# A change to a kernel

A Trainium2 kernel in raw Bass for eight cores. Each change is traced through the code before it is run; then its result is given, and at the end why.

## The inputs

From the reference program:

~~~python
kernel_name = 'mk_prb_d1_jaxref_1024_67bb10'
def setup_inputs(seed: int = 0):
    np.random.seed(seed)
    _w = jnp.asarray
    def _L0_attn_setup():
        import jax, jax.numpy as jnp
        import numpy as np
        DIM = 1024
        HEADS = 16
        HEAD_DIM = 64
        WINDOW = 64
        key = jax.random.key(seed)
        ks = jax.random.split(key, 9)
        s = lambda fan_in: 1.0 / np.sqrt(fan_in)
        x = jax.random.normal(ks[0], (2, 2048, DIM), dtype=jnp.float32)
        W1 = jax.random.uniform(ks[1], (DIM, DIM), jnp.float32, -s(DIM), s(DIM))
        b1 = jax.random.uniform(ks[2], (DIM,), jnp.float32, -s(DIM), s(DIM))
        W2 = jax.random.uniform(ks[3], (DIM, DIM), jnp.float32, -s(DIM), s(DIM))
        b2 = jax.random.uniform(ks[4], (DIM,), jnp.float32, -s(DIM), s(DIM))
        Wg = jax.random.uniform(ks[5], (3 * HEADS * HEAD_DIM, DIM), jnp.float32, -s(DIM), s(DIM))
        bg = jax.random.uniform(ks[6], (3 * HEADS * HEAD_DIM,), jnp.float32, -s(DIM), s(DIM))
        Wo = jax.random.uniform(ks[7], (DIM, HEADS * HEAD_DIM), jnp.float32, -s(HEADS * HEAD_DIM), s(HEADS * HEAD_DIM))
        bo = jax.random.uniform(ks[8], (DIM,), jnp.float32, -s(HEADS * HEAD_DIM), s(HEADS * HEAD_DIM))
        return {'x': x, 'W1': W1, 'b1': b1, 'W2': W2, 'b2': b2, 'Wg': Wg, 'bg': bg, 'Wo': Wo, 'bo': bo}
    _L0_attn_in = _L0_attn_setup()
    def _L0_ffn_setup():
        import jax, jax.numpy as jnp
        import numpy as np
        B, S, D, E, H, K = (4, 2048, 1024, 8, 4096, 2)
        EPS = 1e-06
        def _ln(x, scale, bias):
            m = jnp.mean(x, axis=-1, keepdims=True)
            v = jnp.mean(jnp.square(x - m), axis=-1, keepdims=True)
            return (x - m) * jax.lax.rsqrt(v + EPS) * scale + bias
        key = jax.random.key(seed)
        ks = jax.random.split(key, 4)
        s1 = 1.0 / np.sqrt(D)
        s2 = 1.0 / np.sqrt(H)
        return {'x': jax.random.normal(ks[0], (B, S, D), jnp.float32), 'router_ln_scale': jnp.ones((D,), jnp.float32), 'router_ln_bias': jnp.zeros((D,), jnp.float32), 'router_w': jax.random.normal(ks[1], (E, D), jnp.float32) * s1, 'router_b': jnp.zeros((E,), jnp.float32), 'expert_ln_scale': jnp.ones((E, D), jnp.float32), 'expert_ln_bias': jnp.zeros((E, D), jnp.float32), 'w1': jax.random.normal(ks[2], (E, H, D), jnp.float32) * s1, 'b1': jnp.zeros((E, H), jnp.float32), 'w2': jax.random.normal(ks[3], (E, D, H), jnp.float32) * s2, 'b2': jnp.zeros((E, D), jnp.float32)}
    _L0_ffn_in = _L0_ffn_setup()
    _d = {
        "L0_attn_x": _L0_attn_in["x"],
        "L0_attn_W1": _L0_attn_in["W1"],
        "L0_attn_b1": _L0_attn_in["b1"],
        "L0_attn_W2": _L0_attn_in["W2"],
        "L0_attn_b2": _L0_attn_in["b2"],
        "L0_attn_Wg": _L0_attn_in["Wg"],
        "L0_attn_bg": _L0_attn_in["bg"],
        "L0_attn_Wo": _L0_attn_in["Wo"],
        "L0_attn_bo": _L0_attn_in["bo"],
        "L0_ffn_router_ln_scale": _L0_ffn_in["router_ln_scale"],
        "L0_ffn_router_ln_bias": _L0_ffn_in["router_ln_bias"],
        "L0_ffn_router_w": _L0_ffn_in["router_w"],
        "L0_ffn_router_b": _L0_ffn_in["router_b"],
        "L0_ffn_expert_ln_scale": _L0_ffn_in["expert_ln_scale"],
        "L0_ffn_expert_ln_bias": _L0_ffn_in["expert_ln_bias"],
        "L0_ffn_w1": _L0_ffn_in["w1"],
        "L0_ffn_b1": _L0_ffn_in["b1"],
        "L0_ffn_w2": _L0_ffn_in["w2"],
        "L0_ffn_b2": _L0_ffn_in["b2"],
    }
    _x0 = _d["L0_attn_x"]
    _d["L0_attn_x"] = jax.random.normal(jax.random.fold_in(jax.random.key(seed), 1), (8, 4096, 1024), dtype=_x0.dtype)
    del _x0
    return _d
~~~

## The kernel

This version passes the check below. Parts that the changes do not touch are left out, as marked.

~~~python
import itertools
import numpy as np
import ml_dtypes
import concourse.bass as bass
import concourse.mybir as mybir
from concourse.bass_utils import run_bass_kernel_spmd
F32 = mybir.dt.float32
BF16 = mybir.dt.bfloat16
I32 = mybir.dt.int32
AF = mybir.ActivationFunctionType
ALU = mybir.AluOpType
AX = mybir.AxisListType
D = 1024
T = 4096
NE = 8
HID = 4096
DC = D // 128
TT = T // 128
NPAIR = 8
IB = T // 512
NBB = T // 512
BLK = 256
NPAIRB, NSING = 32, 7
NUNIT = 2 * NPAIRB + NSING
NSLOT = NUNIT * 128
SEQ = [u for j in range(NPAIRB) for u in [(2 * j, 2 * j + 1)] + ([(2 * NPAIRB + j // 4,)] if j % 4 == 3 and j // 4 < NSING else [])]
NBLK = len(SEQ)
UPTO = [0] + list(itertools.accumulate(len(u) for u in SEQ))
PARITY = [sum(len(SEQ[a]) for a in range(b % 2, b + 1, 2)) for b in range(NBLK)]
NCNT = T // 128
FAR = 16384
SKIP = 1 << 20
CROWS = 8
NCONV = 8
CASTS = NE * 512 // CROWS
def steps_of(ib):
    d = 4 * ib
    side = [(d + 1, 0, 64, 448, (0, 128))]
    if d + 4 < TT:
        side.append((d + 4, 448, 448, 64, (0, 64)))
    diagonal = [[(d, 0, 0, 512, (64, 64))], side, [(d + 2, 0, 192, 320, (0, 128)), (d + 3, 320, 320, 192, (0, 128))]]
    out = [[(J, 0, 0, 512, None)] for J in range(d)]
    for place, step in zip((2, 4, 6) if ib == 1 else (2, 5, 8), diagonal):
        out.insert(place, step)
    return out
LEN = [len(steps_of(ib)) for ib in range(IB)]
PER = sum(LEN)
NSTEP = NPAIR * PER
LAG = 3
RING = 4
EVAC = 2
NGRP = 24
def all_steps():
    out = []
    for pr in range(NPAIR):
        for ib in range(IB):
            for i, pieces in enumerate(steps_of(ib)):
                out.append((pr, ib, i, i == LEN[ib] - 1, pieces))
    return out
NS_QK, NS_V, NS_EDGE = 216, 66, 1300
WO_FROM = 24
def filler():
# ... lines 63 to 65 left out
    for pr in range(NPAIR):
        last = pr == NPAIR - 1
        if last:
            cost, ends = [NS_QK] * (16 + 9 * 2 * (TT - 4)), [8, 16] + [16 + 9 * (i + 1) for i in range(2 * (TT - 4))]
        edges = [sum(LEN[:ib]) + LAG for ib in range(IB)]
        first, until = (WO_FROM, PER + LAG) if last else (LAG, PER - 4)
        edge = 0 if last else NS_EDGE
        rate = (sum(cost) - edge * len(edges)) / (until - first)
        budget, used, unit = 0.0, 0.0, 0
        for k in range(PER + (LAG if last else 0)):
            if first <= k < until:
                budget += rate
            if k in edges:
                budget += edge
            if k == until - 1:
                budget = float(sum(cost))
            begun = unit
            while unit < len(cost) and used + cost[unit] <= budget + 1e-6:
                used += cost[unit]
                unit += 1
            plan.append(unit - begun)
            done.append(NGRP * (pr + 1) + sum(e <= unit for e in ends))
        assert unit == len(cost)
    return plan, done
def expert_order():
    n = NBLK * 4
    order = [("first", 0)]
    for k in range(1, n):
        order += [("first", k), ("second", k - 1)]
    return order + [("second", n - 1)]
C_PRI, C_E, C_THR, C_CNT = 0, NE, 2 * NE, 3 * NE
C_BLK = C_CNT + NCNT
C_P = C_BLK + NBLK * NE
C_TOK = C_P + 1
C_Q = C_TOK + TT
C_END = C_Q + 4
def _const_f32():
    c = np.zeros((128, C_END), np.float32)
    p = np.arange(128)
    c[:, C_PRI:C_PRI + NE] = NE - np.arange(NE)
    c[:, C_E:C_E + NE] = np.arange(NE)
    c[:, C_THR:C_THR + 8] = [256 * NPAIRB + 128 * o for o in range(NSING)] + [FAR]
    c[:, C_CNT:C_CNT + NCNT] = 128 * np.arange(NCNT)
    c[:, C_BLK:C_BLK + NBLK * NE] = np.repeat([u[0] // 2 if len(u) == 2 else 4 * (u[0] - 2 * NPAIRB + 1) for u in SEQ], NE)
    c[:, C_P] = p
    c[:, C_TOK:C_TOK + TT] = np.arange(TT) * 128 + p[:, None]
    c[:, C_Q:C_Q + 4] = np.arange(4) * 128 + p[:, None]
    return c
def _const_bf16():
    k = np.arange(128)
    return np.concatenate([np.eye(128), (k[:, None] < k[None, :]), np.ones((128, 128))], 1).astype(ml_dtypes.bfloat16)
def build_nc():
    nc = bass.Bass("TRN2", target_bir_lowering=False)
    def dram(name, shape, dtype, kind):
        return nc.dram_tensor(name, shape, dtype, kind=kind).ap()
    x_h = dram("x", [T, D], F32, "ExternalInput")
    w1ta_h = dram("w1t_a", [D, D], F32, "ExternalInput")
    w2ta_h = dram("w2t_a", [D, D], F32, "ExternalInput")
    wgt_h = dram("wgt", [D, 3 * D], F32, "ExternalInput")
    wot_h = dram("wot", [D, D], F32, "ExternalInput")
# ... lines 126 to 133 left out
    nrm_h = dram("nrm_hbm", [T, D], BF16, "Internal")
    wbf_h = dram("wbf_hbm", [NE * 4 * 128, 16384], BF16, "Internal")
    slot_h = dram("slot_hbm", [NSLOT, 2], F32, "Internal")
    cbf_h = nc.inline_tensor(_const_bf16(), "const_bf16").ap()
    cf_h = nc.inline_tensor(_const_f32(), "const_f32").ap()
    sem = nc.alloc_semaphore
    s_cbf, s_cf, s_pp, s_rb, s_bgr = sem("s_cbf"), sem("s_cf"), sem("s_pp"), sem("s_rb"), sem("s_bgr")
# ... lines 141 to 146 left out
    s_yst = [sem("s_yst0"), sem("s_yst1")]
    s_conv = [sem(f"s_conv{i}") for i in range(NCONV)]
    s_dve, s_act, s_pool = sem("s_dve"), sem("s_act"), sem("s_pool")
    s_const, s_stat, s_rstd, s_xn, s_nrm = sem("s_const"), sem("s_stat"), sem("s_rstd"), sem("s_xn"), sem("s_nrm")
    s_tr, s_xev, s_rmm = sem("s_tr"), sem("s_xev"), sem("s_rmm")
    s_rws, s_brw, s_cb, s_cbs = sem("s_rws"), sem("s_brw"), sem("s_cb"), sem("s_cbs")
    s_mm1, s_a1, s_mm2, s_a2 = sem("s_mm1"), sem("s_a1"), sem("s_mm2"), sem("s_a2")
    s_lgt, s_hot, s_pfx, s_gap, s_gexp, s_pay, s_widx = (
        sem("s_lgt"), sem("s_hot"), sem("s_pfx"), sem("s_gap"), sem("s_gexp"), sem("s_pay"), sem("s_widx"))
    s_fill, s_fillst, s_scat, s_lists = sem("s_fill"), sem("s_fillst"), sem("s_scat"), sem("s_lists")
    s_onesv, s_grp, s_gev = sem("s_onesv"), sem("s_grp"), sem("s_gev")
    s_S, s_ex, s_mk, s_av = sem("s_S"), sem("s_ex"), sem("s_mk"), sem("s_av")
    s_U, s_un = sem("s_U"), sem("s_un")
    s_w = [sem(f"s_w{q}") for q in range(4)]
    s_xg = [sem("s_xg0"), sem("s_xg1")]
    s_ep = [sem(f"s_ep{i}") for i in range(4)]
    s_b2 = [sem("s_b20"), sem("s_b21")]
    s_yg, s_ysc = [sem("s_yg0"), sem("s_yg1")], [sem("s_ysc0"), sem("s_ysc1")]
    s_xtr, s_xe, s_m1, s_h, s_m2 = sem("s_xtr"), sem("s_xe"), sem("s_m1"), sem("s_h"), sem("s_m2")
    s_accb, s_acc = sem("s_accb"), sem("s_acc")
    top = [16512]
    def sb(name, shape, dtype):
        n = int(np.prod(shape[1:])) * (2 if dtype == BF16 else 4)
        t = nc.alloc_sbuf_tensor_at(name, shape, dtype, offset=top[0])
        top[0] += (n + 31) // 32 * 32
        return t
    cbf = sb("cbf", [128, 384], BF16)
    ident, upper, ones = cbf[:, 0:128], cbf[:, 128:256], cbf[:, 256:384]
    bgr = sb("bgr", [128, 24], F32)
    bgv = sb("bgv", [128, 8], BF16)
    widx = sb("widx", [128, NBLK, 4], I32)
    eidx = sb("eidx", [128, NBLK], I32)
    bidx = sb("bidx", [128, NBLK], I32)
    lists = sb("lists", [128, NUNIT, 2], F32)
    sloti = sb("sloti", [128, 2, TT], I32)
    pay = sb("pay", [128, 2, TT, 2], F32)
    fill = lists
    region0 = top[0]
    a2T = sb("a2T", [128, DC, T], BF16)
    region1 = top[0]
    w1ta = sb("w1ta", [128, DC, D], BF16)
    w2ta = sb("w2ta", [128, DC, D], BF16)
    a1bf = sb("a1bf", [128, DC, 512], BF16)
    xnst = sb("xnst", [128, 2, DC, 512], BF16)
    cf = sb("cf", [128, C_END], F32)
    pp = sb("pp", [128, 96], F32)
    b1a, b2a = pp[:, 0:8], pp[:, 8:16]
    rlns, rlnb, rwt = pp[:, 16:24], pp[:, 24:32], pp[:, 32:96]
    st = sb("st", [128, 4, 2, 6], F32)
    mv = sb("mv", [128, 4, 2], F32)
# ... lines 197 to 225 left out
    qT, kT, vaug = (qT0, qT1), (kT0, kT1), (vaug0, vaug1)
    top[0] = region2
    lg = sb("lg", [128, TT, NE], F32)
    rt = [sb(f"rt{i}", [128, TT, NE], F32) for i in range(4)]
    hot1 = sb("hot1", [128, TT, NE], F32)
    hot2 = sb("hot2", [128, TT, NE], F32)
    hotb = sb("hotb", [128, TT, NE], BF16)
    rm = sb("rm", [128, TT, 8], F32)
    ne = sb("ne", [128, 16, NE], F32)
    sg = sb("sg", [128, 16, 8], F32)
    cmpn = sb("cmpn", [128, NE, NCNT], F32)
    cmpf = sb("cmpf", [128, 8, 8], F32)
    cmps = sb("cmps", [128, 2 * TT, 8], F32)
    dlt = sb("dlt", [128, 9], F32)
    cmpb = sb("cmpb", [128, NBLK, NE], F32)
    eb = sb("eb", [128, NBLK], F32)
    same = sb("same", [128, NBLK], F32)
    widf = sb("widf", [128, NBLK, 4], F32)
    slotf = sb("slotf", [128, 2, TT], F32)
    assert top[0] <= region2 + 16384
    top[0] = region2 + 12288 + 16384
    wot_sb = sb("wot_sb", [128, DC, D], BF16)
    xr = sb("xr", [128, 2, D], F32)
    yt = sb("yt", [128, 2, D], F32)
    cvec2 = sb("cvec2", [1, D], BF16)
    bo_sb = yt[0:1, 0, :]
    assert top[0] <= region3
    top[0] = region0
    wq = [sb(f"wq{q}", [128, 16384], BF16) for q in range(4)]
    xg = sb("xg", [128, 2, 2, D], BF16)
    xeT = sb("xeT", [128, 2, DC, BLK], BF16)
    b2s = sb("b2s", [128, 2, D], F32)
    epar = sb("epar", [128, 4, 48], F32)
    assert top[0] <= region2 + 12288 + 16384
    top[0] = region2 + 12288 + 16384
    acc = sb("acc", [128, 2, 2, D], F32)
    top[0] = region3
    hT = sb("hT", [128, 2, 8, BLK], BF16)
    bank = nc.alloc_psum_tensor("bank", [128, 8, 512], F32)
    def bank_bf(b):
        return bank[:, b, :].bitcast(BF16)
# ... lines 267 to 270 left out
    order = expert_order()
    gate = lists[:, :, 1:2]
    def token(c):
        return bass.IndirectOffsetOnAxis(ap=lists[:, c, 0:1].bitcast(I32), axis=0)
    def sync_program(sy):
        sy.dma_start(pp[:], pp_h[:]).then_inc(s_pp, 16)
        for bb in range(2):
            sy.dma_start(xb[:, bb, :, :], x_h[bb * 512:(bb + 1) * 512, :].rearrange(
                "(t p) d -> p t d", p=128)).then_inc(s_x[bb], 16)
            if bb == 0:
                sy.dma_start(cbf[:], cbf_h[:]).then_inc(s_cbf, 16)
                sy.dma_start(bgr[:], bg_h[:]).then_inc(s_bgr, 16)
                sy.dma_start(cf[:], cf_h[:]).then_inc(s_cf, 16)
                sy.dma_start(rbb[:], rb_h.broadcast_to([128, NE])).then_inc(s_rb, 16)
        for bb in range(NBB):
            par = bb % 2
# ... lines 287 to 295 left out
        sy.wait_ge(s_fill, 1)
        sy.dma_start(slot_h.rearrange("(p c) k -> p c k", p=128), fill[:]).then_inc(s_fillst, 16)
        sy.wait_ge(s_scat, 16 * 2 * TT)
        sy.dma_start(lists[:], slot_h.rearrange("(c p) k -> p c k", p=128)).then_inc(s_lists, 16)
        sy.wait_ge(s_av, PER * (NPAIR - 1))
        sy.wait_ge(s_grp, NGRP * NPAIR)
        for t in range(2):
            sy.dma_start(xr[:, t, :], x_h[t * 128:(t + 1) * 128, :]).then_inc(s_xr[t], 16)
        for t in range(TT):
            par = t % 2
            sy.wait_ge(s_gev, NGRP * NPAIR + 2 + 2 * (t + 1))
            if t >= 2:
                sy.wait_ge(s_yst[par], 16 * (t // 2))
            sy.dma_start(y_h[t * 128:(t + 1) * 128, :], yt[:, par, :]).then_inc(s_yst[par], 16)
            if t + 2 < TT:
                sy.wait_ge(s_xr[par], 16 * (t // 2 + 1))
                sy.dma_start(xr[:, par, :], x_h[(t + 2) * 128:(t + 3) * 128, :]).then_inc(s_xr[par], 16)
        sy.wait_ge(s_yst[0], 16 * TT // 2)
        sy.wait_ge(s_yst[1], 16 * TT // 2)
    def gpsimd_program(g):
        n_pool = 0
        last_token, last_row = g.to_reg(T - 1), g.to_reg(NE * 512 - 1)
        def step(ins):
            nonlocal n_pool
            n_pool += 1
            ins.then_inc(s_pool, 1)
            g.wait_ge(s_pool, n_pool)
        def convert(i):
            if i >= NCONV:
                g.wait_ge(s_conv[i % NCONV], 16 * (i // NCONV))
            rows = slice(i * CROWS, (i + 1) * CROWS)
            g.dma_start(wbf_h[rows, :].rearrange("r (k n) -> (r k) n", n=1024),
                        wexp_h[rows, :].rearrange("r (k n) -> (r k) n", n=1024)).then_inc(s_conv[i % NCONV], 16)
        for half in range(2):
            cols = slice(half * 512, (half + 1) * 512)
            g.dma_start(w1ta[:, :, cols], w1ta_h[:, cols].rearrange("(c p) j -> p c j", p=128)).then_inc(s_mlpw1[half], 16)
        def projection_weights(pr, si):
            if pr:
                g.wait_ge(s_wg[si], 16 * pr)
            col = si * D + pr * 128
            g.dma_start(wgs[:, si, :, :], wgt_h[:, col:col + 128].rearrange(
                "(c p) n -> p c n", p=128)).then_inc(s_wg[si], 16)
        step(g.memset(mhalf[:], -0.5))
        n_conv = 0
        for bb in range(NBB):
            par = bb % 2
# ... lines 342 to 345 left out
            if bb >= 2:
                g.wait_ge(s_nrm, bb - 1)
            step(g.tensor_scalar(a, var, 1e-5, None, ALU.add))
            step(g.tensor_tensor(rs1, a, half, ALU.pow))
            step(g.tensor_tensor(a, var, rs1, ALU.mult))
            step(g.tensor_tensor(a, a, rs1, ALU.mult))
            step(g.tensor_scalar(a, a, 1e-6, None, ALU.add))
            step(g.tensor_tensor(rs2, a, half, ALU.pow))
            g.tensor_tensor(rr, rs1, rs2, ALU.mult).then_inc(s_rstd, 1)
            if bb == 0:
                g.dma_start(w2ta[:], w2ta_h.rearrange("(c p) j -> p c j", p=128)).then_inc(s_mlpw2, 16)
            if bb == 2:
                for si in range(3):
                    projection_weights(0, si)
            if bb >= 4:
                for _ in range(64 // CROWS):
                    convert(n_conv)
                    n_conv += 1
        n_scat = 0
        for pr in range(1, NPAIR):
            for si in range(3):
                g.wait_ge(s_grp, NGRP * (pr - 1) + 8 * (si + 1))
                projection_weights(pr, si)
                for i in range((3 if si or pr % 2 else 2) * 64 // CROWS):
                    convert(n_conv)
                    n_conv += 1
                    if i % (64 // CROWS) == 64 // CROWS - 1 and pr == 2 and n_scat < 2 * TT:
                        if n_scat == 0:
                            g.wait_ge(s_fillst, 16)
                            g.wait_ge(s_pay, 1)
                        for _ in range(8):
                            j, t = divmod(n_scat, TT)
                            n_scat += 1
                            g.indirect_dma_start(
                                out=slot_h[:],
                                out_offset=bass.IndirectOffsetOnAxis(ap=sloti[:, j, t:t + 1], axis=0),
                                in_=pay[:, j, t, :], in_offset=None).then_inc(s_scat, 16)
        g.wait_ge(s_S, PER * (NPAIR - 1))
        g.dma_start(wot_sb[:], wot_h.rearrange("(c p) d -> p c d", p=128)).then_inc(s_wot, 16)
        g.wait_ge(s_av, PER * (NPAIR - 1))
        g.dma_start(bo_sb, bo_h[:]).then_inc(s_bo, 16)
        for i in range(NCONV):
            g.wait_ge(s_conv[i], 16 * len(range(i, CASTS, NCONV)))
        g.wait_ge(s_lists, 16)
        g.wait_ge(s_widx, 1)
        def weights(b, q):
            if b:
                g.wait_ge(s_m2, 4 * (b - 1) + q + 1)
                g.wait_ge(s_w[q], 16 * b)
            g.indirect_dma_start(
                out=wq[q][:], out_offset=None, in_=wexp_h[:],
                in_offset=bass.IndirectOffsetOnAxis(ap=widx[:, b, q:q + 1], axis=0),
                bounds_check=last_row, oob_is_err=False).then_inc(s_w[q], 16)
        def rows_in(b):
            if b >= 2:
                g.wait_ge(s_xtr, 2 * (b - 1))
                g.wait_ge(s_xg[b % 2], 16 * PARITY[b - 2])
            for ts, unit in enumerate(SEQ[b]):
                g.indirect_dma_start(
                    out=xg[:, b % 2, ts, :], out_offset=None, in_=nrm_h[:], in_offset=token(unit),
                    bounds_check=last_token, oob_is_err=False).then_inc(s_xg[b % 2], 16)
            if b >= 4:
                g.wait_ge(s_h, 32 * (b - 3))
                g.wait_ge(s_ep[b % 4], 16 * (b // 4))
            g.indirect_dma_start(
                out=epar[:, b % 4, :], out_offset=None, in_=ep_h[:],
                in_offset=bass.IndirectOffsetOnAxis(ap=eidx[:, b:b + 1], axis=0)).then_inc(s_ep[b % 4], 16)
        def bias_in(b):
            if b >= 2:
                g.wait_ge(s_accb, UPTO[b - 1])
                g.wait_ge(s_b2[b % 2], 16 * (b // 2))
            g.indirect_dma_start(
                out=b2s[:, b % 2, :], out_offset=None, in_=b2f_h[:],
                in_offset=bass.IndirectOffsetOnAxis(ap=bidx[:, b:b + 1], axis=0)).then_inc(s_b2[b % 2], 16)
        def sums_in(b):
            for ts, unit in enumerate(SEQ[b]):
                g.indirect_dma_start(
                    out=acc[:, b % 2, ts, :], out_offset=None, in_=y_h[:], in_offset=token(unit),
                    bounds_check=last_token, oob_is_err=False).then_inc(s_yg[b % 2], 16)
        def sums_out(b):
            g.wait_ge(s_acc, 2 * UPTO[b + 1])
            for ts, unit in enumerate(SEQ[b]):
                g.indirect_dma_start(
                    out=y_h[:], out_offset=token(unit), in_=acc[:, b % 2, ts, :], in_offset=None,
                    bounds_check=last_token, oob_is_err=False).then_inc(s_ysc[b % 2], 16)
            g.wait_ge(s_ysc[b % 2], 16 * PARITY[b])
        g.wait_ge(s_grp, NGRP * NPAIR)
        weights(0, 0)
        weights(0, 1)
        g.wait_ge(s_av, NSTEP)
        rows_in(0)
        rows_in(1)
        bias_in(0)
        g.wait_ge(s_grp, n_groups)
        weights(0, 2)
        weights(0, 3)
        g.wait_ge(s_yst[0], 16 * TT // 2)
        g.wait_ge(s_yst[1], 16 * TT // 2)
        sums_in(0)
        for b in range(NBLK):
            if b + 1 < NBLK:
                bias_in(b + 1)
                for q in range(4):
                    weights(b + 1, q)
                    if q == 1 and b + 2 < NBLK:
                        rows_in(b + 2)
            sums_out(b)
            if b + 1 < NBLK:
                sums_in(b + 1)
    def tensor_program(t):
        t.wait_ge(s_brw, 1)
        t.matmul(bank[:, 7, 256:264], ones_f[:], brs[:], start=True, stop=True).then_inc(s_cb, 1)
        t.wait_ge(s_cbf, 16)
        def turn(bb):
            for i in range(4):
                tt = bb * 4 + i
                t.wait_ge(s_xn, tt + 1)
                if tt >= 2:
                    t.wait_ge(s_xev, tt - 1)
                for c in range(DC):
                    ins = t.transpose(bank_bf(tt % 2)[:, c * 128:(c + 1) * 128],
                                      xnbf[:, i, c * 128:(c + 1) * 128], ident)
                ins.then_inc(s_tr, 1)
# ... lines 469 to 479 left out
        for bb in range(NBB):
            for jc in range(DC):
                if bb == 0 and jc % 4 == 0:
                    t.wait_ge(s_mlpw1[jc // 4], 16)
                if bb == NBB - 1 and jc == 2:
                    t.wait_ge(s_xev, TT)
                    t.wait_ge(s_hot, 1)
# ... lines 487 to 510 left out
        def projection(pr):
            for i in range(NGRP):
                n = NGRP * pr + i
                si, g = divmod(i, 8)
                b = 6 + n % 2
                if g == 0:
                    t.wait_ge(s_wg[si], 16 * (pr + 1))
                if n >= 2:
                    t.wait_ge(s_gev, n - 1)
# ... lines 520 to 535 left out
        def output_projection():
# ... lines 537 to 546 left out
            for tt in range(TT):
                for dch in range(2):
# ... lines 549 to 556 left out
                    t.matmul(bank[:, b, :], ones[0:1, :], cvec2[0:1, dch * 512:(dch + 1) * 512],
                             start=False, stop=True).then_inc(s_grp, 1)
                    yield
        def scores(k):
            pr, ib, i, _, pieces = steps[k]
            if i == 0 and ib == 0:
                t.wait_ge(s_gev, NGRP * pr + 16)
            if k >= 2:
# ... lines 565 to 572 left out
        def values(k):
# ... lines 574 to 584 left out
            for h in range(2):
                for j, (J, c0, q0, n, _) in enumerate(pieces):
                    ins = t.matmul(bank[:, 4 + h, q0:q0 + n], vaug[pr % 2][:, J, h * 64:h * 64 + 128],
                                   pbuf[:, k % RING, h, c0:c0 + n], start=(i == 0),
                                   stop=(last and j == len(pieces) - 1))
            ins.then_inc(s_av, 1)
        t.wait_ge(s_hot, 1)
        for _ in projection(0):
            pass
        t.wait_ge(s_widx, 1)
        for k in range(NSTEP + LAG):
            if k < NSTEP:
                if k % PER == 0:
                    pr = k // PER
                    between = projection(pr + 1) if pr + 1 < NPAIR else output_projection()
                scores(k)
            for _ in range(plan[k]):
# ... lines 602 to 605 left out
        def turn_tokens(b, half):
            if b or half:
                t.wait_ge(s_xe, 2 * b + half)
            t.wait_ge(s_xg[b % 2], 16 * PARITY[b])
            for c in range(4):
                for ts in range(len(SEQ[b])):
                    kc = 4 * half + c
                    ins = t.transpose(bank_bf(3)[:, c * 256 + ts * 128:c * 256 + ts * 128 + 128],
                                      xg[:, b % 2, ts, kc * 128:(kc + 1) * 128], ident)
            ins.then_inc(s_xtr, 1)
        for _ in range(9 * 2 * 2):
            next(between)
        turn_tokens(0, 0)
        for _ in range(9 * 2):
            next(between)
        turn_tokens(0, 1)
        for _ in between:
            pass
        t.wait_ge(s_U, NPAIR * IB)
        t.wait_ge(s_gev, n_groups)
        for which, k in order:
            b, q = divmod(k, 4)
            nu = len(SEQ[b])
            if which == "first":
                t.wait_ge(s_w[q], 16 * (b + 1))
                if q == 0:
                    t.wait_ge(s_xe, 2 * (b + 1))
                for js in range(8):
                    m = (k * 8 + js) // 2
                    if js % 2 == 0 and m >= 3:
                        t.wait_ge(s_h, 2 * m - 4)
                    for kc in range(DC):
                        ins = t.matmul(bank[:, m % 3, (js % 2) * BLK:(js % 2) * BLK + 128 * nu],
                                       wq[q][:, kc * 1024 + js * 128:kc * 1024 + js * 128 + 128],
                                       xeT[:, b % 2, kc, 0:128 * nu], start=(kc == 0), stop=(kc == DC - 1))
                    ins.then_inc(s_m1, 1)
                if q in (1, 2) and b + 1 < NBLK:
                    turn_tokens(b + 1, q - 1)
            else:
                t.wait_ge(s_h, 8 * (k + 1))
                for ts in range(nu):
                    if q == 0 and b:
                        t.wait_ge(s_acc, 2 * UPTO[b - 1] + 2 * min(ts + 1, len(SEQ[b - 1])))
                    for js in range(8):
                        for dch in range(2):
                            ins = t.matmul(bank[:, 4 + 2 * ts + dch, :], hT[:, k % 2, js, ts * 128:(ts + 1) * 128],
                                           wq[q][:, 8192 + js * 1024 + dch * 512:8192 + js * 1024 + (dch + 1) * 512],
                                           start=(q == 0 and js == 0), stop=(q == 3 and js == 7))
                ins.then_inc(s_m2, 1)
    def scalar_program(sc):
        for bb in range(NBB):
            for jc in range(DC):
                if bb == 0 and jc == 0:
                    sc.wait_ge(s_pp, 16)
                sc.wait_ge(s_mm1, bb * DC + jc + 1)
                if jc == 0 and bb:
                    sc.wait_ge(s_mm2, DC * bb)
                sc.activation(a1bf[:, jc, :], bank[:, 2 + jc % 2, :], AF.Silu, bias=b1a[:, jc:jc + 1]).then_inc(s_a1, 1)
# ... lines 664 to 670 left out
        for k in range(NSTEP):
            n = sum(p[3] for p in steps[k][4])
            sc.wait_ge(s_S, k + 1)
            if k >= RING:
# ... lines 675 to 678 left out
        sc.wait_ge(s_un, NPAIR * IB)
        for k in range(4 * NBLK):
            b, q = divmod(k, 4)
            n_tok = 128 * len(SEQ[b])
            if q == 0:
                sc.wait_ge(s_ep[b % 4], 16 * (b // 4 + 1))
            for js in range(8):
                n = k * 8 + js
                if js % 2 == 0:
                    sc.wait_ge(s_m1, n + 2)
                if js == 0 and k >= 2:
                    sc.wait_ge(s_m2, k - 1)
                sc.activation(hT[:, k % 2, js, 0:n_tok], bank[:, (n // 2) % 3, (js % 2) * BLK:(js % 2) * BLK + n_tok],
                              AF.Gelu, bias=epar[:, b % 4, q * 8 + js:q * 8 + js + 1]).then_inc(s_h, 1)
    def vector_program(v):
        done = 0
        def step(ins):
            nonlocal done
            done += 1
            ins.then_inc(s_dve, 1)
            v.wait_ge(s_dve, done)
        v.memset(ones_f[:], 1.0)
        v.wait_ge(s_pp, 16)
        rw = rwt.rearrange("p (c e) -> p c e", e=NE)
        v.tensor_tensor(rws[:], rw, rlns.unsqueeze(2).broadcast_to([128, DC, NE]), ALU.mult).then_inc(s_rws, 1)
        step(v.tensor_tensor(brw[:], rw, rlnb.unsqueeze(2).broadcast_to([128, DC, NE]), ALU.mult))
        v.reduce_sum(brs[:].unsqueeze(2), brw[:].rearrange("p c e -> p e c"), axis=AX.X).then_inc(s_brw, 1)
        def statistics(bb):
            v.wait_ge(s_x[bb % 2], 16 * (bb // 2 + 1))
            for i in range(4):
                for h in range(2):
                    ins = v.bn_stats(st[:, i, h, :], xb[:, bb % 2, i, h * 512:(h + 1) * 512])
            step(ins)
            for i in range(4):
                ins = v.bn_aggr(mv[:, i, :], st[:, i, :, :].rearrange("p h s -> p (h s)"))
            ins.then_inc(s_stat, 1)
# ... lines 715 to 729 left out
        def columns(bb):
            for i in range(4):
                tt = bb * 4 + i
                v.wait_ge(s_tr, tt + 1)
                if i == 0 and bb >= 2:
                    v.wait_ge(s_mm1, DC * (bb - 1))
                    v.wait_ge(s_rmm, 4 * (bb - 1))
                v.tensor_copy(xnst[:, bb % 2, :, i * 128:(i + 1) * 128],
                              bank_bf(tt % 2).rearrange("p (c t) -> p c t", c=DC)).then_inc(s_xev, 1)
# ... lines 739 to 757 left out
        def first_of_the_largest(src, hot, col):
            step(v.reduce_max(rm[:, :, col:col + 1], src[:], axis=AX.X))
            step(v.tensor_tensor(rt[0][:], src[:], rm[:, :, col:col + 1].broadcast_to(all3), ALU.is_equal))
            step(v.tensor_tensor(rt[0][:], rt[0][:], pri, ALU.mult))
            step(v.reduce_max(rm[:, :, 2:3], rt[0][:], axis=AX.X))
            step(v.tensor_tensor(hot[:], rt[0][:], rm[:, :, 2:3].broadcast_to(all3), ALU.is_equal))
# ... lines 764 to 772 left out
        whole = bank[:, 0, 256:512].rearrange("p (t e) -> p t e", e=NE)
# ... lines 774 to 783 left out
        def running(dst, op, a, b):
            w = dst.shape[-1]
            chain = (dst, a, b, dst)
            for i, d in enumerate((1, 2, 4)):
                v.tensor_copy(chain[i + 1][:, 0:d], chain[i][:, 0:d])
                step(v.tensor_tensor(chain[i + 1][:, d:w], chain[i][:, d:w], chain[i][:, 0:w - d], op))
# ... lines 790 to 802 left out
        step(v.tensor_tensor(first_p, upto, prs, ALU.subtract))
        v.tensor_scalar(near, first_p, 256.0, None, ALU.mult)
        v.tensor_scalar(limit, prs, 256.0, None, ALU.mult)
        step(v.tensor_scalar(far, place, 128.0, float(FAR), ALU.mult, ALU.add))
        step(v.scalar_tensor_tensor(far, upto, -256.0, far, ALU.mult, ALU.add))
        n7 = NSING
# ... lines 809 to 815 left out
        step(v.tensor_tensor(rank, rank, free, ALU.subtract))
        step(v.tensor_tensor(cmpf[:, 0:n7, 0:n7], rank.unsqueeze(1).broadcast_to([128, n7, n7]),
                             iota[:, 0:n7].unsqueeze(2).broadcast_to([128, n7, n7]), ALU.is_equal))
        step(v.tensor_tensor(cmpf[:, 0:n7, 0:n7], cmpf[:, 0:n7, 0:n7],
                             where.unsqueeze(1).broadcast_to([128, n7, n7]), ALU.mult))
        v.memset(dlt[:, 0:1], 0.0)
        v.memset(dlt[:, 8:9], float((256 * NPAIRB - FAR) // 128))
        step(v.reduce_sum(moved.unsqueeze(2), cmpf[:, 0:n7, 0:n7], axis=AX.X))
        step(v.tensor_tensor(dlt[:, 1:8], moved, iota[:, 0:n7], ALU.subtract))
        step(v.tensor_tensor(sg[:, 10, :], dlt[:, 1:9], dlt[:, 0:8], ALU.subtract))
        step(v.tensor_scalar(sg[:, 11, :], sg[:, 10, :], 128.0, None, ALU.mult))
        step(v.tensor_tensor(rt[2][:], total[:], inside, ALU.add))
        step(v.tensor_tensor(rt[2][:], rt[2][:], whole, ALU.subtract))
        step(v.tensor_tensor(rt[3][:], rt[2][:], limit.unsqueeze(1).broadcast_to(all3), ALU.is_ge))
        step(v.tensor_tensor(rt[3][:], rt[3][:], far.unsqueeze(1).broadcast_to(all3), ALU.mult))
        step(v.tensor_tensor(rt[2][:], rt[2][:], near.unsqueeze(1).broadcast_to(all3), ALU.add))
        step(v.tensor_tensor(rt[2][:], rt[2][:], rt[3][:], ALU.add))
        for j, hot in enumerate((hot1, hot2)):
            step(v.tensor_tensor(rt[3][:], rt[2][:], hot[:], ALU.mult))
            step(v.reduce_sum(slotf[:, j, :].unsqueeze(2), rt[3][:], axis=AX.X))
        every = [128, 2 * TT, 8]
        slots = slotf[:].rearrange("p j t -> p (j t)")
        step(v.tensor_tensor(cmps[:], slots.unsqueeze(2).broadcast_to(every),
                             cf[:, C_THR:C_THR + 8].unsqueeze(1).broadcast_to(every), ALU.is_ge))
        step(v.tensor_tensor(cmps[:], cmps[:], sg[:, 11, :].unsqueeze(1).broadcast_to(every), ALU.mult))
        step(v.reduce_sum(lg[:, 0:8, :].rearrange("p t e -> p (t e)").unsqueeze(2), cmps[:], axis=AX.X))
        step(v.tensor_tensor(slots, slots, lg[:, 0:8, :].rearrange("p t e -> p (t e)"), ALU.add))
        step(v.tensor_copy(sloti[:], slotf[:]))
        step(v.tensor_tensor(cmpb[:], cf[:, C_BLK:C_BLK + NBLK * NE].rearrange("p (b e) -> p b e", e=NE),
                             upto.unsqueeze(1).broadcast_to([128, NBLK, NE]), ALU.is_ge))
        step(v.reduce_sum(eb[:].unsqueeze(2), cmpb[:], axis=AX.X))
        step(v.tensor_scalar(eb[:], eb[:], float(NE - 1), None, ALU.min))
        v.tensor_scalar(tmp, upto, 2.0, None, ALU.mult)
        step(v.tensor_scalar(gone, rank, float(2 * NPAIRB), None, ALU.add))
        step(v.tensor_tensor(cmpf[:, 0:n7, :], gone.unsqueeze(2).broadcast_to([128, n7, NE]),
                             tmp.unsqueeze(1).broadcast_to([128, n7, NE]), ALU.is_ge))
        step(v.reduce_sum(who.unsqueeze(2), cmpf[:, 0:n7, :], axis=AX.X))
        step(v.scalar_tensor_tensor(gone, who, float(NE) - 0.5, free, ALU.is_lt, ALU.mult))
        v.tensor_tensor(who, who, gone, ALU.mult)
        v.tensor_tensor(taken, taken, iota[:, 0:n7], ALU.mult)
        step(v.tensor_tensor(free, free, gone, ALU.subtract))
        step(v.tensor_tensor(who, who, later, ALU.add))
        step(v.tensor_tensor(who, who, taken, ALU.add))
        single = eb[:, 0:5 * n7].rearrange("p (s k) -> p s k", k=5)[:, :, 4]
        step(v.tensor_tensor(single, single, free, ALU.mult))
        step(v.tensor_tensor(single, single, who, ALU.add))
        v.memset(same[:, 0:1], 0.0)
        step(v.tensor_tensor(same[:, 1:NBLK], eb[:, 1:NBLK], eb[:, 0:NBLK - 1], ALU.is_equal))
        v.tensor_copy(bidx[:], eb[:])
        v.tensor_scalar(eidx[:], eb[:], 128.0, cf[:, C_P:C_P + 1], ALU.mult, ALU.add)
        step(v.scalar_tensor_tensor(widf[:], eb[:].unsqueeze(2).broadcast_to([128, NBLK, 4]), 512.0,
                                    cf[:, C_Q:C_Q + 4].unsqueeze(1).broadcast_to([128, NBLK, 4]), ALU.mult, ALU.add))
        step(v.scalar_tensor_tensor(widf[:], same[:].unsqueeze(2).broadcast_to([128, NBLK, 4]), float(SKIP),
                                    widf[:], ALU.mult, ALU.add))
        v.tensor_copy(widx[:], widf[:]).then_inc(s_widx, 1)
        v.wait_ge(s_nst[0], 16 * NBB // 2)
        v.wait_ge(s_nst[1], 16 * NBB // 2)
        v.wait_ge(s_tr, TT)
        v.memset(vaug0[:, :, 64:128], 1.0).then_inc(s_onesv, 1)
        def projected(n):
            pr, i = divmod(n, NGRP)
            b = 6 + n % 2
            v.wait_ge(s_grp, n + 1)
            if pr < NPAIR:
                si, g = divmod(i, 8)
                if pr >= 2 and g == 0:
                    v.wait_ge(s_S, PER * (pr - 1))
                    v.wait_ge(s_av, PER * (pr - 1))
                if si < 2:
                    dst = (qT, kT)[si][pr % 2]
                    v.tensor_scalar(dst[:, g * 512:(g + 1) * 512], bank[:, b, :], bgr[:, si * 8 + pr:si * 8 + pr + 1],
                                    None, ALU.add).then_inc(s_gev, 1)
                else:
                    v.tensor_copy(
                        vaug[pr % 2][:, 4 * g:4 * g + 4, :].rearrange("p t (a d) -> p t a d", d=64)[:, :, 0:3:2, :],
# ... lines 891 to 893 left out
            if i < 2:
# ... lines 895 to 897 left out
                return
            tt, dch = divmod(i - 2, 2)
            par = tt % 2
            if dch == 0:
# ... lines 902 to 910 left out
        v.wait_ge(s_gexp, 1)
        step(v.tensor_scalar(rm[:, :, 5:6], rm[:, :, 4:5], 1.0, None, ALU.add))
        step(v.reciprocal(rm[:, :, 6:7], rm[:, :, 5:6]))
        for j in range(2):
            v.tensor_copy(pay[:, j, :, 0:1].bitcast(I32), cf[:, C_TOK:C_TOK + TT].unsqueeze(2))
        v.tensor_copy(pay[:, 0, :, 1:2], rm[:, :, 6:7])
        v.tensor_tensor(pay[:, 1, :, 1:2], rm[:, :, 6:7], rm[:, :, 4:5], ALU.mult).then_inc(s_pay, 1)
        v.wait_ge(s_pay, 1)
        v.memset(vaug1[:, :, 64:128], 1.0).then_inc(s_onesv, 1)
        def normalize_sums(pr, ib):
# ... lines 921 to 924 left out
            step(v.reciprocal(rden[:], den[:].rearrange("p (b j) -> p b j", j=32)[:, :, 0]))
            step(v.transpose(den[:].rearrange("p (b j) -> p b j", j=32), rden[:].unsqueeze(2).broadcast_to([128, 16, 32])))
            yield
            for h in range(2):
# ... lines 929 to 934 left out
        for k in range(NSTEP + EVAC):
            if k < NSTEP and any(p[4] for p in steps[k][4]):
                v.wait_ge(s_ex, k + 1)
                for _, c0, _, _, (m0, w) in steps[k][4]:
# ... lines 939 to 957 left out
        for _ in sums:
# ... lines 959 to 962 left out
        def tokens_half(b, half):
            v.wait_ge(s_ep[b % 4], 16 * (b // 4 + 1))
            v.wait_ge(s_xtr, 2 * b + half + 1)
            if b >= 2:
                v.wait_ge(s_m1, 32 * (b - 1))
            for c in range(4):
                kc = 4 * half + c
                n_tok = 128 * len(SEQ[b])
                ins = v.tensor_scalar(xeT[:, b % 2, kc, 0:n_tok], bank_bf(3)[:, c * 256:c * 256 + n_tok],
                                      epar[:, b % 4, 32 + kc:33 + kc], epar[:, b % 4, 40 + kc:41 + kc],
                                      ALU.mult, ALU.add)
            ins.then_inc(s_xe, 1)
# ... lines 975 to 1007 left out
def _chunks(a):
    return np.reshape(a, (DC, 128)).T
def _prep_host(inputs):
    A = np.ascontiguousarray
# ... lines 1012 to 1036 left out
def kernel(**inputs):
    in_maps = _prep_host({k: np.asarray(v) for k, v in inputs.items()})
    nc = build_nc()
    res = run_bass_kernel_spmd(nc, in_maps, core_ids=list(range(8)))
    out = np.stack([np.asarray(r["y"]) for r in res.results], axis=0)
    return out.astype(np.float32)
~~~

## The check

Each version is built for the chip and then run in the instruction-level simulator with its race detector on. The run must end, and the outputs must be finite and agree with the reference within bounds. A version can fail by a data race, a semaphore race, a deadlock, NaN or inf, wrong values, a read of memory that it has not written, or a refusal by the build. The simulator fills memory that was never written with NaN and refuses most reads of bytes that still belong to an earlier tile. The race detector takes semaphore waits and drains, with what follows from them, as order. Queue order serves between TensorE's matmuls and transposes, except in the row-tile case below; on another engine it does not order a compute instruction's write after an earlier compute instruction's read, whatever the distance. It also counts as data races, when nothing orders them, two engines on one PSUM bank and 32-partition quadrant, reads included; two matmuls from different row tiles of one tiling mode into one bank and quadrant; and two Pool instructions in which different Q7 cores both read or both write the same 16 partitions, the cores being counted from each operand's start partition. A wait on an engine's compute instruction covers its earlier compute instructions. Most reads of SBUF or PSUM bytes last written under another tensor's name are refused, padding included.

## Change 1, to the kernel above

~~~diff
--- before.py
+++ after.py
@@ -32,7 +32,12 @@
 SKIP = 1 << 20
 CROWS = 8
 NCONV = 8
-CASTS = NE * 512 // CROWS
+PER_EXPERT = 512 // CROWS
+CASTS = NE * PER_EXPERT
+EARLY, LATE = 3, 16
+BESIDE = [b for b in range(NBLK) if b % 5 < 3][:(NE - EARLY) * PER_EXPERT // LATE]
+CAST_UPTO = [EARLY * PER_EXPERT + LATE * sum(a <= b for a in BESIDE) for b in range(NBLK)]
+READY = [(EARLY * PER_EXPERT if b < 3 else CAST_UPTO[b - 3]) // PER_EXPERT - 1 for b in range(NBLK)]
 def steps_of(ib):
     d = 4 * ib
     side = [(d + 1, 0, 64, 448, (0, 128))]
@@ -98,12 +103,14 @@
 C_P = C_BLK + NBLK * NE
 C_TOK = C_P + 1
 C_Q = C_TOK + TT
-C_END = C_Q + 4
+C_READY = C_Q + 4
+C_END = C_READY + NBLK
 def _const_f32():
     c = np.zeros((128, C_END), np.float32)
     p = np.arange(128)
     c[:, C_PRI:C_PRI + NE] = NE - np.arange(NE)
     c[:, C_E:C_E + NE] = np.arange(NE)
+    c[:, C_READY:C_READY + NBLK] = READY
     c[:, C_THR:C_THR + 8] = [256 * NPAIRB + 128 * o for o in range(NSING)] + [FAR]
     c[:, C_CNT:C_CNT + NCNT] = 128 * np.arange(NCNT)
     c[:, C_BLK:C_BLK + NBLK * NE] = np.repeat([u[0] // 2 if len(u) == 2 else 4 * (u[0] - 2 * NPAIRB + 1) for u in SEQ], NE)
@@ -175,6 +182,7 @@
     bgr = sb("bgr", [128, 24], F32)
     bgv = sb("bgv", [128, 8], BF16)
     widx = sb("widx", [128, NBLK, 4], I32)
+    lidx = sb("lidx", [128, NBLK, 4], I32)
     eidx = sb("eidx", [128, NBLK], I32)
     bidx = sb("bidx", [128, NBLK], I32)
     lists = sb("lists", [128, NUNIT, 2], F32)
@@ -241,6 +249,8 @@
     eb = sb("eb", [128, NBLK], F32)
     same = sb("same", [128, NBLK], F32)
     widf = sb("widf", [128, NBLK, 4], F32)
+    wlat = sb("wlat", [128, NBLK, 4], F32)
+    late = sb("late", [128, NBLK], F32)
     slotf = sb("slotf", [128, 2, TT], F32)
     assert top[0] <= region2 + 16384
     top[0] = region2 + 12288 + 16384
@@ -366,35 +376,40 @@
             for si in range(3):
                 g.wait_ge(s_grp, NGRP * (pr - 1) + 8 * (si + 1))
                 projection_weights(pr, si)
-                for i in range((3 if si or pr % 2 else 2) * 64 // CROWS):
+                for _ in range(min(64 // CROWS, EARLY * PER_EXPERT - n_conv)):
                     convert(n_conv)
                     n_conv += 1
-                    if i % (64 // CROWS) == 64 // CROWS - 1 and pr == 2 and n_scat < 2 * TT:
-                        if n_scat == 0:
-                            g.wait_ge(s_fillst, 16)
-                            g.wait_ge(s_pay, 1)
-                        for _ in range(8):
-                            j, t = divmod(n_scat, TT)
-                            n_scat += 1
-                            g.indirect_dma_start(
-                                out=slot_h[:],
-                                out_offset=bass.IndirectOffsetOnAxis(ap=sloti[:, j, t:t + 1], axis=0),
-                                in_=pay[:, j, t, :], in_offset=None).then_inc(s_scat, 16)
+                if pr >= 2 and n_scat < 2 * TT:
+                    if n_scat == 0:
+                        g.wait_ge(s_fillst, 16)
+                        g.wait_ge(s_pay, 1)
+                    for _ in range(8):
+                        j, t = divmod(n_scat, TT)
+                        n_scat += 1
+                        g.indirect_dma_start(
+                            out=slot_h[:],
+                            out_offset=bass.IndirectOffsetOnAxis(ap=sloti[:, j, t:t + 1], axis=0),
+                            in_=pay[:, j, t, :], in_offset=None).then_inc(s_scat, 16)
         g.wait_ge(s_S, PER * (NPAIR - 1))
         g.dma_start(wot_sb[:], wot_h.rearrange("(c p) d -> p c d", p=128)).then_inc(s_wot, 16)
         g.wait_ge(s_av, PER * (NPAIR - 1))
         g.dma_start(bo_sb, bo_h[:]).then_inc(s_bo, 16)
-        for i in range(NCONV):
-            g.wait_ge(s_conv[i], 16 * len(range(i, CASTS, NCONV)))
         g.wait_ge(s_lists, 16)
         g.wait_ge(s_widx, 1)
         def weights(b, q):
+            if q == 0 and (b == 0 or READY[b] > READY[b - 1]):
+                for i in range(NCONV):
+                    g.wait_ge(s_conv[i], 16 * len(range(i, (READY[b] + 1) * PER_EXPERT, NCONV)))
             if b:
                 g.wait_ge(s_m2, 4 * (b - 1) + q + 1)
-                g.wait_ge(s_w[q], 16 * b)
+                g.wait_ge(s_w[q], 32 * b)
+            g.indirect_dma_start(
+                out=wq[q][:], out_offset=None, in_=wbf_h[:],
+                in_offset=bass.IndirectOffsetOnAxis(ap=widx[:, b, q:q + 1], axis=0),
+                bounds_check=last_row, oob_is_err=False).then_inc(s_w[q], 16)
             g.indirect_dma_start(
                 out=wq[q][:], out_offset=None, in_=wexp_h[:],
-                in_offset=bass.IndirectOffsetOnAxis(ap=widx[:, b, q:q + 1], axis=0),
+                in_offset=bass.IndirectOffsetOnAxis(ap=lidx[:, b, q:q + 1], axis=0),
                 bounds_check=last_row, oob_is_err=False).then_inc(s_w[q], 16)
         def rows_in(b):
             if b >= 2:
@@ -447,6 +462,10 @@
                 bias_in(b + 1)
                 for q in range(4):
                     weights(b + 1, q)
+                    if b in BESIDE and q:
+                        for _ in range(LATE // 2 if q == 3 else LATE // 4):
+                            convert(n_conv)
+                            n_conv += 1
                     if q == 1 and b + 2 < NBLK:
                         rows_in(b + 2)
             sums_out(b)
@@ -627,7 +646,7 @@
             b, q = divmod(k, 4)
             nu = len(SEQ[b])
             if which == "first":
-                t.wait_ge(s_w[q], 16 * (b + 1))
+                t.wait_ge(s_w[q], 32 * (b + 1))
                 if q == 0:
                     t.wait_ge(s_xe, 2 * (b + 1))
                 for js in range(8):
@@ -867,7 +886,14 @@
                                     cf[:, C_Q:C_Q + 4].unsqueeze(1).broadcast_to([128, NBLK, 4]), ALU.mult, ALU.add))
         step(v.scalar_tensor_tensor(widf[:], same[:].unsqueeze(2).broadcast_to([128, NBLK, 4]), float(SKIP),
                                     widf[:], ALU.mult, ALU.add))
-        v.tensor_copy(widx[:], widf[:]).then_inc(s_widx, 1)
+        step(v.tensor_tensor(late[:], eb[:], cf[:, C_READY:C_READY + NBLK], ALU.is_gt))
+        step(v.scalar_tensor_tensor(wlat[:], late[:].unsqueeze(2).broadcast_to([128, NBLK, 4]), float(SKIP),
+                                    widf[:], ALU.mult, ALU.add))
+        step(v.tensor_copy(widx[:], wlat[:]))
+        step(v.tensor_scalar(late[:], late[:], -1.0, 1.0, ALU.mult, ALU.add))
+        step(v.scalar_tensor_tensor(wlat[:], late[:].unsqueeze(2).broadcast_to([128, NBLK, 4]), float(SKIP),
+                                    widf[:], ALU.mult, ALU.add))
+        v.tensor_copy(lidx[:], wlat[:]).then_inc(s_widx, 1)
         v.wait_ge(s_nst[0], 16 * NBB // 2)
         v.wait_ge(s_nst[1], 16 * NBB // 2)
         v.wait_ge(s_tr, TT)
~~~

### Trace

1. The diff, in order.
 - Module constants: `PER_EXPERT`, `CASTS`, `EARLY`, `LATE`, `BESIDE`, `CAST_UPTO`, `READY`.
 - A `C_READY` column group at the end of `cf`; `C_END` grows by NBLK.
 - New SBUF: `lidx` (before region0), and `wlat` and `late` in the routing overlay.
 - Pool loop over `pr`: casts stop at 192; the slot scatters spread over pr >= 2.
 - The wait for all casts leaves the prologue; `weights` gets a wait per expert, and two gathers into `wq[q]` from `wbf_h` and `wexp_h`, with `s_w` counted in 32s.
 - The main Pool loop issues the late casts.
 - TensorE waits for `32 * (b + 1)`.
 - VectorE computes `late`, `wlat`, `widx`, `lidx`; `s_widx` moves to the `lidx` copy.

2. Constants. NBLK = 32 + 7 = 39. PER_EXPERT = 64 and CASTS = 512, as before. `BESIDE` keeps 5*64/16 = 20 blocks: 0, 1, 2, 5, 6, 7, 10, 11, 12, 15, 16, 17, 20, 21, 22, 25, 26, 27, 30, 31. `CAST_UPTO[0]` = 208, `[5]` = 256, `[11]` = 320, `[17]` = 384, `[25]` = 448, `[31]` = 512. So `READY` is 2 through block 7, 3 from block 8, 4 from 14, 5 from 20, 6 from 28, 7 from 34. All names used are defined above their use.

3. Space. The overlay at region2 asserts 16384 bytes: lg 1024, rt 4096, hot1 and hot2 2048, hotb 512, rm 1024, ne 512, sg 512, cmpn 1024, cmpf 256, cmps 2048, dlt 64, cmpb 1248, eb 160, same 160, widf 640, wlat 640, late 160, slotf 256. Running: 5120, 7168, 7680, 8704, 9216, 9728, 10752, 11008, 13056, 13120, 14368, 14528, 14688, 15328, 15968, 16128, 16384. The assertion is `<=`, so it holds with zero bytes spare. `lidx` adds 640 and `cf` 160 to what lies above; the whole total cannot be formed because the region2/region3 lines are left out.

4. Do the widened overlay bytes meet another tile's life? They stay inside the window asserted before, and the new reads end with the `lidx` copy, which carries `s_widx`. TensorE does `t.wait_ge(s_widx, 1)` before any `scores`, and VectorE memsets `vaug0` only after it. The owners of those bytes before routing are in unprinted lines; the new writes come after the whole printed routing chain, and `late` and `wlat` are each written whole before being read.

5. VectorE arithmetic. `late = eb > READY`, through `step`. `wlat = late*SKIP + widf`, `step`; `widx` copy, `step`; `late = 1 - late` in place, `step`; `wlat` again, `step`; `lidx`. Each overwrite follows a waited reader, so no write after read is open. Values reach at most 2*2^20 + 4095, exact in fp32. For a block with same = 0: if eb <= READY, widx is in range and lidx out of range; otherwise the reverse. With same = 1 both are out of range, and `wq[q]` keeps the preceding block's equal expert. `eb` has its single-block corrections before this point. The selection is right, whichever source is used: both give the same rows in bf16.

6. Cast counts. Four turns bb = 4..7 cast 8 each: 32. Then 160 remain, 8 per (pr, si): 20 of the 21 visits, the last giving 0. At the prologue n_conv = 192. `weights(0, 0)` waits `16 * 24` on each of 8 semaphores, and 24 casts each have been issued. In iteration b, q = 1, 2, 3 cast 4, 4, 8 = 16, matching `CAST_UPTO`.

7. Can a later wait ask for an unissued cast? `weights(8, 0)` runs in iteration 7 and needs 256 casts; the fourth beside block, 5, finished issuing in iteration 5. `weights(34, 0)` runs in iteration 33 and needs 512, issued by iteration 31. No cycle. Each `s_conv` slot is waited to its full count before its next cast is issued, so a later cast cannot fill an earlier count.

8. Does a gather from `wbf_h` overlap a cast in flight? Rows gathered belong to experts <= READY[b], all waited; later casts write higher experts. By actual addresses they are disjoint. If the detector charged the whole of `wbf_h[:]`, there would be a race; but the 64 scatters to `slot_h[:]` run in groups of eight with no wait inside a group and pass, as do the paired scatters to `y_h[:]`, which speaks for addresses by index.

9. Scatters. Eight per visit from pr = 2: pr 2 gives 24, pr 3 gives 48, pr 4 reaches 64 at si = 1. `sloti` and `pay` lie below region0, outside every overlay. `s_fillst` and `s_pay` are still waited before the first. `sync` waits for 16*64 ahead of work that starts near pair 7, so it gets `lists` in time. Closed.

10. `s_w`. Two gathers add 32 per block. Pool waits `32 * b` before block b's pair and TensorE waits `32 * (b + 1)`, reachable only when both have ended. The Trainium skill warns about two DMAs sharing a semaphore because an intermediate count proves nothing; no wait here asks for an intermediate count.

11. The two gathers of one (b, q) both name `out=wq[q][:]` with nothing between them. Do both write the same bytes? The Trainium skill says two DMAs through one engine are not ordered, so queue position does not help. What separates them is the bounds check: `eb` is per block and the selection uses one value for all partitions, so one gather has every index above `last_row` and, with `oob_is_err=False`, transfers nothing. No byte is written twice. The remaining question is whether the detector charges a dropped row to the static destination. The Trainium skill does not say; the earlier dropped write of a repeated expert was waited on both sides and decides nothing.

12. WAR on `wq[q]`: `s_m2 >= 4*(b-1)+q+1` still stands before the pair, for both gathers. The first gather is bf16 to bf16, the second casts from the Pool queue, which is where casts are allowed.

13. Weighing. Counts, selection, space and waits close. The riskiest access is the second unordered gather into `wq[q][:]`; complementary indices from `late` and `1 - late` leave only one of the two moving data. If dropped rows were still charged as writes, the first failure would be a data race at `weights(0, 0)`. The forecast is a pass, with that doubt.

Verdict before the run: it passes the check (chance of passing: 66 in 100).

### Result

The version failed with a data race.

~~~text
RaceCondition: Single-core race (core 0)
WRITE(wq0_112) without proper synchronization with prior op WRITE(wq0_112) that updates s_w0 to 16, but this WRITE only waited on s_w0 >= 0. Both are SDMA packets (numbered per (queue, engine) ring, over the whole run, in the order their producers registered them): prior is packets on SWDGE queue 0 (qPoolDynamic) engines 0,1,2,3,4,5,6,7,8,9,10,11,12,13,14,15 (#285 on engine 0); current is packets on SWDGE queue 0 (qPoolDynamic) engines 0,1,2,3,4,5,6,7,8,9,10,11,12,13,14,15 (#286 on engine 0): same ring (engine 0), but no packet from #285 up to (not including) #286 carries DMB or WB, and a bit  [cut]
Prior Instruction I-39558 :  PL DMACopy out=[dt.bfloat16@wq0_112_set:[[16384, 128], [1, 16384]]] in=[dt.bfloat16@wbf_hbm_set:[[16384, 4096], [1, 16384]], dt.int32@widx_46_set:[[156, 128], [1, 1]], R[Pool_val_4095_38846]] queue=qPoolDynamic mode=Copy oob_is_err=False cce_op=AluOpType.bypass single_packet=False ant_dge_precooked=False  update:S[s_w0]+=16
Current Instruction I-39559 :  PL DMACopy out=[dt.bfloat16@wq0_112_set:[[16384, 128], [1, 16384]]] in=[dt.float32@wexp_set:[[16384, 4096], [1, 16384]], dt.int32@lidx_47_set:[[156, 128], [1, 1]], R[Pool_val_4095_38846]] queue=qPoolDynamic mode=Copy oob_is_err=False cce_op=AluOpType.bypass single_packet=False ant_dge_precooked=False  update:S[s_w0]+=16
  Fil
~~~

## Trying a fix

The message names two unordered writes of `wq0`: the prior gather from `wbf_hbm`, which takes `s_w0` to 16, and the current gather from `wexp`, which waited only for `s_w0 >= 0`. They are the pair in `weights(0, 0)`. The change added the `wbf_h` gather in front of the `wexp_h` one with no wait between them. Both are in one ring, #285 and #286 on engine 0, where a write after an earlier write is not ordered; the message is cut after that. Step 11 counted on complementary indices, but the detector charges `out=wq[q][:]` for both. A repair must order the second gather after the first one's full count. For block b that count is `32 * b + 16`. The wait inside `weights` serves all four q and every block; no other printed pair has this shape.

~~~diff
--- before.py
+++ after.py
@@ -408,4 +408,5 @@
                 in_offset=bass.IndirectOffsetOnAxis(ap=widx[:, b, q:q + 1], axis=0),
                 bounds_check=last_row, oob_is_err=False).then_inc(s_w[q], 16)
+            g.wait_ge(s_w[q], 32 * b + 16)
             g.indirect_dma_start(
                 out=wq[q][:], out_offset=None, in_=wexp_h[:],
~~~

Before block b's pair `s_w[q]` stands at `32 * b`, so `32 * b + 16` can only mean that the first gather ended; the second then brings it to `32 * (b + 1)`, as TensorE expects. The gather needs nothing issued later, so no deadlock arises, and space is unchanged. The risk left is a hidden one: late casts into `wbf_h` beside gathers of it, clean only if rows are charged by index. A pass is the likelier result. Chance of passing: 77 in 100.

The patched version passed the check.

The pass confirms that a wait for the first gather's full count is enough for the check; no chip ran the patched version. It cures the reported fault by ordering the two writes. It gives up any overlap of the two gathers and holds Pool's later issues until the first ends, even when that one moves no row. Both sources, the late casts and their counts stay. No other printed place needs the same mend.

## Why change 1 failed

The rule is that two gathers on Pool's queue which name the same static SBUF destination bytes need a semaphore wait or an explicit drain between them; in one ring a write after an earlier write is not ordered. Before the change there was one gather per block and q, and `g.wait_ge(s_w[q], 16 * b)` stood before the next one into that tile.

Whether a chip would be harmed is unclear: with the indices traced, one gather of the pair should move nothing.

The trace in hindsight. Step 11 went wrong. It found the pair, said that "queue position does not help", and asked whether a dropped row is charged to the destination. It left that undecided, and step 13 forecast a pass on "complementary indices". That relied on index values to separate two writes of a whole-tile `out=`.

The printed code gave no support for that. The gathers that the passing kernel leaves unordered within one tile, such as those of `rows_in` into `xg` and of `sums_in` into `acc`, name different slices. No unordered pair of gathers with the same destination bytes stood there as a precedent.

Step 8's precedent does not reach this pair. The scatters to `slot_h[:]` and `y_h[:]` have the index on the output side with a DRAM destination, so they say nothing about a static SBUF destination. They are also writes against writes, so they did not show how an indexed read of `wbf_h` is charged against a plain write to it. The run of the patched version bears step 8's conclusion out for a gather issued after casts: it keeps `in_=wbf_h[:]`, the next q's gather is issued with no wait for the late casts just issued, and no race was reported. It does not test a cast beside an earlier gather, because the added wait lets each `wbf_h` gather end before Pool issues the casts that follow.

Step 10's counts hold, but a full count on the pair does not order its two members.

To carry over. When a change splits one gather into two with complementary, bounds-dropped indices and the same static destination, look for a semaphore wait between them; same-queue order is none, and index values should not be relied on to separate the writes.
